# A change to a kernel

A Trainium2 kernel in Tile for eight cores. Each change is traced through the code before it is run; then its result is given, and at the end why.

## The inputs

From the reference program:

~~~python
kernel_name = 'mk_decoder_preln_d1_seqx_r8_fc74ea'
~~~

The reference program's inputs, by name, type and shape, before any split over the cores:

~~~text
x: bfloat16 [128, 64, 128]
ctx_1024: bfloat16 [128, 64, 128]
L0_attn_Wqkv: bfloat16 [128, 3072]
L0_attn_Wo: bfloat16 [1024, 128]
L0_attn_bo: bfloat16 [128]
L0_xattn_Wq: bfloat16 [128, 128]
L0_xattn_Wk: bfloat16 [128, 128]
L0_xattn_Wv: bfloat16 [128, 128]
L0_xattn_Wo: bfloat16 [128, 128]
L0_ffn_gate_w: bfloat16 [16, 128]
L0_ffn_gate_b: bfloat16 [16]
L0_ffn_We1: bfloat16 [16, 128, 64]
L0_ffn_be1: bfloat16 [16, 64]
L0_ffn_We2: bfloat16 [16, 64, 128]
L0_ffn_be2: bfloat16 [16, 128]
L0_ffn_We3: bfloat16 [16, 128, 64]
L0_ffn_be3: bfloat16 [16, 64]
L0_ffn_ws1: bfloat16 [128, 128]
L0_ffn_bs1: bfloat16 [128]
L0_ffn_ws2: bfloat16 [128, 128]
L0_ffn_bs2: bfloat16 [128]
L0_ffn_ws3: bfloat16 [128, 128]
L0_ffn_bs3: bfloat16 [128]
~~~

## The kernel

This version passes the check below.

~~~python
import math
import ml_dtypes
import numpy as np
from concourse import bass, mybir
from concourse.kernels.custom_comms.operand import get_peer_info
from concourse.libnrt import ArmIdentity
F32 = mybir.dt.float32
BF16 = mybir.dt.bfloat16
ACT = mybir.ActivationFunctionType
ALU = mybir.AluOpType
AX = mybir.AxisListType
NCORES = 8
NH = 2
HB = 8
HT = 512
NJ = 4
NEG = -1.0e9
def input_shard_spec():
    ax = ("core_a", "core_b", "hbm")
    return {"x": (ax, None, None), "ctx_1024": (ax, None, None)}
def _consts():
    bf = ml_dtypes.bfloat16
    p = np.arange(128)
    ident = np.eye(128, dtype=np.float32)
    pool = np.zeros((128, 16), np.float32)
    pool[p, (p // 64) * 8 + (p % 64) // 8] = 1.0 / 64.0
    hm = np.zeros((128, 4), np.float32)
    hm[p, (p // 8) % 4] = 1.0
    ca = np.concatenate([ident, pool, hm], axis=1).astype(bf)
    lm = np.zeros((128, 8, 2, 64), np.float32)
    for k in range(64):
        lm[k, :, :, k] = 1.0
    for h in range(16):
        lm[64 + h, h // 2, h % 2, :] = 1.0
    cm = np.zeros((128, 8, 64), np.float32)
    q = np.arange(64)
    cm[:64] = np.where(q[:, None] > q[None, :], NEG, 0.0)[:, None, :]
    cb = np.concatenate([lm.reshape(128, 1024), cm.reshape(128, 512)], axis=1).astype(bf)
    ce = np.zeros((16, 8, 2, 64), np.float32)
    for e in range(16):
        ce[e, e // 2, e % 2, :] = 1.0
    return ca, cb, ce.reshape(16, 1024).astype(bf)
def kernel(tc, ins, outs):
    nc = tc.nc
    ins = {k: v[tuple(slice(None) for _ in v.shape)] for k, v in ins.items()}
    out = outs[0][:, :, :].flatten().rearrange("(r h j p d) -> r h p j d", r=NCORES, h=NH, j=NJ, p=128)
    ca_np, cb_np, ce_np = _consts()
    ca_d = nc.inline_tensor(ca_np, name="cst_a")
    cb_d = nc.inline_tensor(cb_np, name="cst_b")
    ce_d = nc.inline_tensor(ce_np, name="cst_e")
    from contextlib import ExitStack
    with ExitStack() as es:
        cp = es.enter_context(tc.tile_pool(name="const", bufs=1))
        wp = es.enter_context(tc.tile_pool(name="work", bufs=2))
        pw = es.enter_context(tc.tile_pool(name="pwarm", bufs=1, space=bass.MemoryType.PSUM))
        pp = es.enter_context(tc.tile_pool(name="psum", bufs=7, space=bass.MemoryType.PSUM))
        def ps(dtype=F32):
            return pp.tile([128, 512 if dtype == F32 else 1024], dtype, tag="ps", name="ps")
        def ct(shape, dtype, name):
            return cp.tile(shape, dtype, name=name)
        def wt(shape, dtype, name):
            return wp.tile(shape, dtype, name=name)
        xr = ins["x"].flatten().rearrange("(h j p d) -> h p j d", h=NH, j=NJ, p=128)
        cr = ins["ctx_1024"].flatten().rearrange("(h j p d) -> h p j d", h=NH, j=NJ, p=128)
        xin = [ct([128, NJ, 128], BF16, f"xin{h}") for h in range(NH)]
        cin = [ct([128, NJ, 128], BF16, f"cin{h}") for h in range(NH)]
        ca = ct([128, 148], BF16, "ca")
        cb = ct([128, 1536], BF16, "cb")
        ce = ct([128, 1024], BF16, "ce")
        wqkv = ct([128, 3072], BF16, "wqkv")
        wo = ct([128, 8, 128], BF16, "wo")
        xw = ct([128, 4, 128], BF16, "xw")
        we1 = ct([128, 16, 64], BF16, "we1")
        we3 = ct([128, 16, 64], BF16, "we3")
        we2 = ct([128, 8, 128], BF16, "we2")
        ws1 = ct([128, 128], BF16, "ws1")
        ws3 = ct([128, 128], BF16, "ws3")
        ws2 = ct([128, 128], BF16, "ws2")
        gw = ct([16, 128], BF16, "gw")
        gb = ct([128, 16], BF16, "gb")
        bo = ct([1, 128], BF16, "bo")
        b13 = ct([18, 128], BF16, "b13")
        b2a = ct([128, 128], BF16, "b2a")
        nc.sync.dma_start(xin[0][:], xr[0])
        nc.scalar.preload_act_table_set("natural_log_exp_and_others")
        nc.scalar.dma_start(ca[:], ca_d[:, :])
        nc.sync.dma_start(wqkv[:, 0:1024], ins["L0_attn_Wqkv"][:, 0:1024])
        nc.scalar.dma_start(wqkv[:, 1024:2048], ins["L0_attn_Wqkv"][:, 1024:2048])
        nc.sync.dma_start(xin[1][:], xr[1])
        nc.sync.dma_start(wqkv[:, 2048:3072], ins["L0_attn_Wqkv"][:, 2048:3072])
        nc.sync.dma_start(wo[:], ins["L0_attn_Wo"].rearrange("(h p) d -> p h d", p=128))
        nc.gpsimd.dma_start(bo[:], ins["L0_attn_bo"].rearrange("(o d) -> o d", o=1))
        nc.gpsimd.dma_start(xw[:, 1, :], ins["L0_xattn_Wk"][:, :])
        nc.gpsimd.dma_start(xw[:, 2, :], ins["L0_xattn_Wv"][:, :])
        nc.gpsimd.dma_start(xw[:, 0, :], ins["L0_xattn_Wq"][:, :])
        nc.gpsimd.dma_start(xw[:, 3, :], ins["L0_xattn_Wo"][:, :])
        nc.sync.dma_start(cin[0][:], cr[0])
        nc.sync.dma_start(cin[1][:], cr[1])
        nc.sync.dma_start(cb[:], cb_d[:, :])
        nc.sync.dma_start(we1[:], ins["L0_ffn_We1"].rearrange("e d i -> d e i"))
        nc.sync.dma_start(we3[:], ins["L0_ffn_We3"].rearrange("e d i -> d e i"))
        nc.sync.dma_start(we2[:], ins["L0_ffn_We2"].rearrange("(a b) i d -> (b i) a d", b=2))
        nc.sync.dma_start(ws1[:], ins["L0_ffn_ws1"][:, :])
        nc.sync.dma_start(ws3[:], ins["L0_ffn_ws3"][:, :])
        nc.sync.dma_start(ws2[:], ins["L0_ffn_ws2"][:, :])
        nc.sync.dma_start(gw[:], ins["L0_ffn_gate_w"][:, :])
        nc.sync.dma_start(gb[:], ins["L0_ffn_gate_b"].rearrange("(o d) -> o d", o=1).broadcast_to([128, 16]))
        nc.vector.memset(b2a[:], 0.0)
        nc.gpsimd.memset(ce[:].bitcast(F32), 0.0)
        nc.sync.dma_start(ce[0:16, :], ce_d[:, :])
        nc.sync.dma_start(b13[0:8, :], ins["L0_ffn_be1"].rearrange("(a b) i -> a (b i)", b=2))
        nc.sync.dma_start(b13[8:16, :], ins["L0_ffn_be3"].rearrange("(a b) i -> a (b i)", b=2))
        nc.sync.dma_start(b13[16:17, :], ins["L0_ffn_bs1"].rearrange("(o d) -> o d", o=1))
        nc.sync.dma_start(b13[17:18, :], ins["L0_ffn_bs3"].rearrange("(o d) -> o d", o=1))
        nc.sync.dma_start(b2a[0:16, :], ins["L0_ffn_be2"][:, :])
        nc.sync.dma_start(b2a[16:17, :], ins["L0_ffn_bs2"].rearrange("(o d) -> o d", o=1))
        ident = ca[:, 0:128]
        poolm = ca[:, 128:144]
        ones = ct([1, 128], BF16, "ones")
        nc.vector.memset(ones[:], 1.0)
        mhalf = ct([128, NJ], F32, "mhalf")
        nc.vector.memset(mhalf[:], -0.5)
        vaug = [ct([128, HB, 8, 18], BF16, f"vaug{h}") for h in range(NH)]
        vapad = [ct([128, 8, HB, 32], BF16, f"vapad{h}") for h in range(NH)]
        cta = [ct([128, HT], BF16, f"cta{h}") for h in range(NH)]
        for h in range(NH):
            nc.gpsimd.memset(vapad[h][:].bitcast(F32), 0.0)
            nc.gpsimd.memset(vaug[h][:].bitcast(F32), 0.0)
            nc.gpsimd.memset(vaug[h][0:64, :, :, 8:9], 1.0)
            nc.gpsimd.memset(vaug[h][64:128, :, :, 17:18], 1.0)
            nc.gpsimd.memset(cta[h][:].bitcast(F32), 0.0)
            nc.gpsimd.memset(cta[h][0:17, :], 1.0)
        wqT = ct([128, 8, 128], BF16, "wqT")
        wkT = ct([128, 8, 128], BF16, "wkT")
        xwT = ct([128, 4, 128], BF16, "xwT")
        gwT = ct([128, 16], BF16, "gwT")
        b13T = ct([128, 18], F32, "b13T")
        def wprep_x():
            t = ps(BF16)
            for k in range(4):
                nc.tensor.transpose(t[:, k * 128:(k + 1) * 128], xw[:, k, :], ident)
            nc.scalar.copy(xwT[:], t[:, 0:512].rearrange("p (a b) -> p a b", a=4))
        def wprep_a():
            for dst, off in ((wqT, 0), (wkT, 1024)):
                t = ps(BF16)
                for k in range(8):
                    nc.tensor.transpose(t[:, k * 128:(k + 1) * 128], wqkv[:, off + k * 128: off + (k + 1) * 128], ident)
                nc.scalar.copy(dst[:], t[:].rearrange("p (a b) -> p a b", a=8))
        def wprep_f():
            t = ps(BF16)
            nc.tensor.transpose(t[:, 0:16], gw[:], ident[0:16, 0:16])
            nc.tensor.transpose(t[:, 32:50], b13[:], ident[0:18, 0:18])
            nc.vector.tensor_copy(gwT[:], t[:, 0:16])
            nc.vector.tensor_copy(b13T[:], t[:, 32:50])
        def layernorm(src, name, on_pool=False):
            st = wt([128, NJ, 6], F32, "st")
            mv = wt([128, NJ, 2], F32, "mv")
            for j in range(NJ):
                nc.vector.bn_stats(st[:, j, :], src[:, j, :])
            for j in range(NJ):
                nc.vector.bn_aggr(mv[:, j, :], st[:, j, :])
            rs = wt([128, NJ], F32, "rs")
            ve = wt([128, NJ], F32, "ve")
            nc.vector.tensor_scalar(ve[:], mv[:, :, 1], 1e-5, None, op0=ALU.add)
            if on_pool:
                nc.gpsimd.tensor_tensor(rs[:], ve[:], mhalf[:], op=ALU.pow)
            else:
                lv = wt([128, NJ], F32, "lv")
                nc.scalar.activation(lv[:], ve[:], ACT.Ln)
                nc.scalar.activation(rs[:], lv[:], ACT.Exp, scale=-0.5)
            xn = wt([128, NJ, 128], BF16, name)
            for j in range(NJ):
                nc.vector.tensor_scalar(xn[:, j, :], src[:, j, :], mv[:, j, 0:1], rs[:, j:j + 1],
                                        op0=ALU.subtract, op1=ALU.mult)
            return xn
        def transpose4(xn, name, engine):
            t = ps(BF16)
            for j in range(NJ):
                nc.tensor.transpose(t[:, j * 128:(j + 1) * 128], xn[:, j, :], ident)
            o = wt([128, HT], BF16, name)
            if engine == "act":
                nc.scalar.copy(o[:], t[:, 0:512])
            else:
                nc.vector.tensor_copy(o[:], t[:, 0:512])
            return o
        S = [dict() for _ in range(NH)]
        wbank = pw.tile([128, 512], F32, name="wbank")
        zero = ct([128, 512], BF16, "zero")
        nc.vector.memset(zero[:].bitcast(F32), 0.0)
        def warm(src=None, n=1):
            src = zero[:] if src is None else src
            if len(src.shape) > 2:
                names = "abcde"[:len(src.shape) - 1]
                src = src.rearrange("p " + " ".join(names) + " -> p (" + " ".join(names) + ")")
            for _ in range(n):
                nc.tensor.matmul(wbank[:], lhsT=zero[:, 0:128], rhs=src, start=True, stop=True)
        def ctx_prep(h):
            cT = transpose4(cin[h], "ctxT", "act")
            kt = ps()
            nc.tensor.matmul(kt[:], lhsT=xwT[:, 1, :], rhs=cT[:], start=True, stop=True)
            ks = wt([128, HT], BF16, "ks")
            nc.scalar.copy(ks[:], kt[:])
            km = wt([128, HB, 4, 64], BF16, "km")
            for m in range(4):
                nc.gpsimd.tensor_scalar(km[:, :, m, :], ks[:].rearrange("p (b t) -> p b t", b=HB),
                                        ca[:, 144 + m:145 + m], None, op0=ALU.mult)
            for half in range(2):
                vp = ps()
                for bb in range(4):
                    b = half * 4 + bb
                    for h2 in range(2):
                        nc.tensor.matmul(vp[h2 * 64:(h2 + 1) * 64, bb * 128:(bb + 1) * 128],
                                         lhsT=cT[:, b * 64:(b + 1) * 64], rhs=xwT[:, 2, :], start=True, stop=True)
                for h2 in range(2):
                    src = vp[h2 * 64:(h2 + 1) * 64, :].rearrange("p (b c t d) -> p (b c) t d", b=4, c=8, t=2)[:, :, h2, :]
                    dst = vaug[h][h2 * 64:(h2 + 1) * 64, half * 4:half * 4 + 4, :, h2 * 9:h2 * 9 + 8].rearrange(
                        "p b c d -> p (b c) d")
                    nc.scalar.copy(dst, src)
            S[h]["km"] = km
        def attn(h):
            xn = layernorm(xin[h], "xn")
            yield
            xT = transpose4(xn, "xnT", "act")
            pt = ps()
            for j in range(NJ):
                nc.tensor.matmul(pt[:, j * 16:(j + 1) * 16], lhsT=xn[:, j, :], rhs=poolm, start=True, stop=True)
            P = wt([128, 64], BF16, "P")
            nc.vector.tensor_copy(P[:], pt[:, 0:64])
            warm(xT[:])
            yield
            ap_ = ps()
            for k in range(8):
                nc.tensor.matmul(ap_[:, k * 64:(k + 1) * 64], lhsT=wqkv[:, k * 128:(k + 1) * 128], rhs=P[:],
                                 start=True, stop=True)
            ag = wt([128, 8, 64], BF16, "ag")
            nc.scalar.copy(ag[:], ap_[:].rearrange("p (a b) -> p a b", a=8))
            warm(xT[:])
            yield
            par = []
            for wi, (w, nm) in enumerate(((wkT, "pa"), (wqT, "ra"))):
                dst = wt([128, HB, 8, 2, 8], BF16, nm)
                banks = [ps(), ps()]
                for k in range(8):
                    for h2 in range(2):
                        nc.tensor.matmul(banks[h2][:, k * 64:(k + 1) * 64], lhsT=w[h2 * 64:(h2 + 1) * 64, k, :],
                                         rhs=ag[h2 * 64:(h2 + 1) * 64, k, :], start=True, stop=True)
                for h2 in range(2):
                    src = banks[h2][:].rearrange("p (k b i) -> p b k i", k=8, b=HB)
                    if h2 == 0 or wi == 0:
                        nc.scalar.copy(dst[:, :, :, h2, :], src)
                    else:
                        nc.vector.tensor_copy(dst[:, :, :, h2, :], src)
                par.append(dst)
            pa, ra = par
            warm(ag[:])
            yield
            s1 = ps()
            for b in range(HB):
                nc.tensor.matmul(s1[:, b * 64:(b + 1) * 64], lhsT=pa[:, b].rearrange("p k t i -> p (k t i)"),
                                 rhs=xT[:, b * 64:(b + 1) * 64], start=True, stop=True)
            s2 = ps()
            for b in range(HB):
                j, b2 = b // 2, b % 2
                nc.tensor.matmul(s2[b2 * 64:(b2 + 1) * 64, j * 128:(j + 1) * 128], lhsT=xT[:, b * 64:(b + 1) * 64],
                                 rhs=ra[:, b].rearrange("p k t i -> p (k t i)"), start=True, stop=True)
            yield
            def softmax(s, n, m, nm):
                mx = wt([128, n], F32, nm + "m")
                v = s[:].rearrange("p (n m) -> p n m", n=n)
                nc.vector.tensor_reduce(mx[:], v, axis=AX.X, op=ALU.max)
                d = wt([128, n, m], F32, nm + "d")
                nc.vector.tensor_tensor(d[:], v, mx[:].unsqueeze(2).broadcast_to([128, n, m]), op=ALU.subtract)
                e = wt([128, n, m], BF16, nm + "e")
                nc.scalar.activation(e[:], d[:], ACT.Exp)
                sm = wt([128, n], F32, nm + "s")
                nc.vector.tensor_reduce(sm[:], e[:], axis=AX.X, op=ALU.add)
                rc = wt([128, n], F32, nm + "r")
                nc.vector.reciprocal(rc[:], sm[:])
                return e, rc
            e1, r1 = softmax(s1, 8, 64, "a")
            e2, r2 = softmax(s2, 64, 8, "b")
            warm(ra[:, 0:4], 2)
            warm(e1[:], 2)
            p2 = wt([128, 64, 8], BF16, "p2")
            nc.vector.tensor_tensor(p2[:], e2[:], r2[:].unsqueeze(2).broadcast_to([128, 64, 8]), op=ALU.mult)
            yield
            def tr(src, nm):
                t = ps(BF16)
                for j in range(NJ):
                    nc.tensor.transpose(t[:, j * 128:(j + 1) * 128], src[:, j * 128:(j + 1) * 128], ident)
                o = wt([128, NJ, 128], BF16, nm)
                nc.scalar.copy(o[:], t[:, 0:512].rearrange("p (a b) -> p a b", a=NJ))
                return o
            p1T = tr(e1[:].rearrange("p n m -> p (n m)"), "p1T")
            p2T = tr(p2[:].rearrange("p n m -> p (n m)"), "p2T")
            yield
            warm(e2[:], 2)
            ub = [ps(), ps()]
            for j in range(NJ):
                for b2 in range(2):
                    r = slice(b2 * 64, (b2 + 1) * 64)
                    nc.tensor.matmul(ub[b2][:, j * 128:(j + 1) * 128], lhsT=xn[r, j, :], rhs=p1T[r, j, :],
                                     start=True, stop=True)
            uT = wt([128, 16, NJ, 2, 8], BF16, "uT")
            for b2 in range(2):
                src = ub[b2][:].rearrange("p (j h i) -> p h j i", j=NJ, h=16)
                nc.scalar.copy(uT[:, :, :, b2, :], src)
            yield
            warm(p1T[:], 1)
            va = ps()
            for hh in range(16):
                k, h2 = hh // 2, hh % 2
                nc.tensor.matmul(va[h2 * 64:(h2 + 1) * 64, k * 64:(k + 1) * 64],
                                 lhsT=wqkv[:, 2048 + hh * 64:2048 + (hh + 1) * 64],
                                 rhs=uT[:, hh].rearrange("p j t i -> p (j t i)"), start=True, stop=True)
            for h2 in range(2):
                r = slice(h2 * 64, (h2 + 1) * 64)
                for u in range(2):
                    src = va[r, :].rearrange("p (g u b i) -> p g u b i", g=4, u=2, b=HB)[:, :, u]
                    dst = vapad[h][r].rearrange("p (g u) b c -> p g u b c", u=2)[:, :, u, :, u * 16 + h2 * 8:u * 16 + h2 * 8 + 8]
                    nc.scalar.copy(dst, src)
            yield
            warm(uT[:, 0:8], 1)
            ys = wt([128, HB, 128], BF16, "ys")
            for half in range(2):
                y = ps()
                for bb in range(4):
                    b = half * 4 + bb
                    for u in range(2):
                        for g in range(4):
                            nc.tensor.matmul(y[g * 32:(g + 1) * 32, bb * 128:(bb + 1) * 128],
                                             lhsT=vapad[h][:, 2 * g + u, b, :], rhs=wo[:, 2 * g + u, :],
                                             start=(u == 0), stop=(u == 1), tile_position=(0, 32 * g))
                nc.vector.tensor_tensor(ys[:, half * 4:half * 4 + 4, :], y[:].rearrange("p (b d) -> p b d", b=4),
                                        r1[:, half * 4:half * 4 + 4].unsqueeze(2).broadcast_to([128, 4, 128]), op=ALU.mult)
            yield
            warm(p2T[:], 1)
            ao = ps()
            nc.tensor.matmul(ao[:], lhsT=ones[:], rhs=bo[:].unsqueeze(1).broadcast_to([1, 4, 128]), start=True, stop=False,
                             skip_group_check=True)
            for b in range(HB):
                j, b2 = b // 2, b % 2
                nc.tensor.matmul(ao[b2 * 64:(b2 + 1) * 64, j * 128:(j + 1) * 128],
                                 lhsT=p2T[:, j, b2 * 64:(b2 + 1) * 64], rhs=ys[:, b, :], start=False, stop=True,
                                 skip_group_check=True)
            x1 = wt([128, NJ, 128], F32, "x1")
            nc.vector.tensor_tensor(x1[:], ao[:].rearrange("p (j d) -> p j d", j=NJ), xin[h][:], op=ALU.add)
            S[h]["x1"] = x1
        def xattn(h):
            x1, km = S[h]["x1"], S[h]["km"]
            xn = layernorm(x1, "xn")
            yield
            xT = transpose4(xn, "xnT", "act")
            yield
            qp = ps()
            nc.tensor.matmul(qp[:], lhsT=xwT[:, 0, :], rhs=xT[:], start=True, stop=True)
            qT = wt([128, HT], BF16, "qT")
            nc.scalar.copy(qT[:], qp[:])
            yield
            cmask = cb[:, 1024:1536]
            pts = []
            for quad in range(2):
                banks = [ps() for _ in range(4)]
                for g in range(4):
                    for u in range(2):
                        nc.tensor.matmul(banks[g][:, u * 256:(u + 1) * 256],
                                         lhsT=cb[:, (2 * g + u) * 128:(2 * g + u + 1) * 128],
                                         rhs=cmask[:, quad * 256:(quad + 1) * 256],
                                         start=(u == 0), stop=False, skip_group_check=True)
                for bb in range(4):
                    b = quad * 4 + bb
                    for u in range(2):
                        for g in range(4):
                            r = slice(32 * g, 32 * g + 32)
                            nc.tensor.matmul(banks[g][:, u * 256 + bb * 64:u * 256 + (bb + 1) * 64],
                                             lhsT=km[r, b, 2 * u:2 * u + 2, :].rearrange("p t k -> p (t k)"),
                                             rhs=qT[r, b * 64:(b + 1) * 64],
                                             start=False, stop=True, skip_group_check=True, tile_position=(32 * g, 0))
                yield
                p = wt([128, 4, 2, 4, 64], BF16, "pt")
                for g in range(4):
                    nc.scalar.activation(p[:, g].rearrange("p u b q -> p (u b q)"), banks[g][:], ACT.Exp,
                                         scale=1.0 / math.sqrt(8.0))
                pts.append(p)
            yield
            conc = wt([128, NJ, 128], BF16, "conc")
            for quad in range(2):
                av = ps()
                for bb in range(4):
                    b = quad * 4 + bb
                    jj, b2 = bb // 2, bb % 2
                    for k in range(8):
                        g, u = k // 2, k % 2
                        nc.tensor.matmul(av[b2 * 64:(b2 + 1) * 64, jj * 144 + k * 18:jj * 144 + (k + 1) * 18],
                                         lhsT=pts[quad][:, g, u, bb, :], rhs=vaug[h][:, b, k, :], start=True, stop=True)
                v = av[:, 0:288].rearrange("p (n c) -> p n c", c=9)
                rc = wt([128, 32], F32, "rcx")
                nc.vector.reciprocal(rc[:], v[:, :, 8])
                nc.vector.tensor_tensor(conc[:, quad * 2:quad * 2 + 2, :].rearrange("p j (h d) -> p (j h) d", d=8),
                                        v[:, :, 0:8], rc[:].unsqueeze(2).broadcast_to([128, 32, 8]), op=ALU.mult)
            yield
            cT = transpose4(conc, "concT", "act")
            yield
            xo = ps()
            for j in range(NJ):
                nc.tensor.matmul(xo[:, j * 128:(j + 1) * 128], lhsT=cT[:, j * 128:(j + 1) * 128], rhs=xwT[:, 3, :],
                                 start=True, stop=True)
            x2 = wt([128, NJ, 128], F32, "x2")
            nc.vector.tensor_tensor(x2[:], xo[:].rearrange("p (j d) -> p j d", j=NJ), x1[:], op=ALU.add)
            S[h]["x2"] = x2
        gbe = ct([128, 16], F32, "gbe")
        eps_i = ct([128, 16], F32, "eps_i")
        def gate_const():
            for e in range(16):
                nc.gpsimd.memset(eps_i[:, e:e + 1], -e * 2.0 ** -26)
            nc.gpsimd.tensor_tensor(gbe[:], gb[:], eps_i[:], op=ALU.add)
        GJ = NH * NJ
        def gate(xTs):
            V = nc.vector
            gp = ps()
            for h in range(NH):
                while xTf[h] is None:
                    yield
                for j in range(NJ):
                    nc.tensor.matmul(gp[:, (h * NJ + j) * 16:(h * NJ + j + 1) * 16], lhsT=xTs[h][:, j * 128:(j + 1) * 128],
                                     rhs=gwT[:], start=True, stop=True)
            g3 = gp[:, 0:128].rearrange("p (j e) -> p j e", e=16)
            mx = wt([128, GJ], F32, "gmx")
            V.tensor_reduce(mx[:], g3, axis=AX.X, op=ALU.max)
            yield
            d = wt([128, GJ, 16], F32, "gd")
            V.tensor_tensor(d[:], g3, mx[:].unsqueeze(2).broadcast_to([128, GJ, 16]), op=ALU.subtract)
            P = nc.gpsimd
            th = wt([128, GJ, 16], F32, "gth")
            nc.scalar.activation(th[:], d[:], ACT.Tanh, scale=0.5)
            yield
            rd = wt([128, GJ, 16], F32, "grd")
            V.tensor_scalar(rd[:], th[:], -1.0, 1.0, op0=ALU.mult, op1=ALU.add)
            V.reciprocal(rd[:], rd[:])
            nm = wt([128, GJ, 16], F32, "gnm")
            P.tensor_scalar(nm[:], th[:], 1.0, None, op0=ALU.add)
            yield
            e = wt([128, GJ, 16], F32, "ge")
            P.tensor_tensor(e[:], nm[:], rd[:], op=ALU.mult)
            s8 = wt([128, GJ, 8], F32, "gs8")
            P.tensor_tensor(s8[:], e[:, :, 0:8], e[:, :, 8:16], op=ALU.add)
            s4 = wt([128, GJ, 4], F32, "gs4")
            P.tensor_tensor(s4[:], s8[:, :, 0:4], s8[:, :, 4:8], op=ALU.add)
            s2 = wt([128, GJ, 2], F32, "gs2")
            P.tensor_tensor(s2[:], s4[:, :, 0:2], s4[:, :, 2:4], op=ALU.add)
            sm = wt([128, GJ], F32, "gs")
            P.tensor_tensor(sm[:], s2[:, :, 0], s2[:, :, 1], op=ALU.add)
            yield
            rc = wt([128, GJ], F32, "gr")
            V.reciprocal(rc[:], sm[:])
            orig = wt([128, GJ, 16], F32, "gorig")
            P.tensor_tensor(orig[:], e[:], rc[:].unsqueeze(2).broadcast_to([128, GJ, 16]), op=ALU.mult)
            sc = wt([128, GJ, 16], F32, "gsc")
            P.tensor_tensor(sc[:], orig[:], gbe[:].unsqueeze(1).broadcast_to([128, GJ, 16]), op=ALU.add)
            yield
            v4 = sc[:].rearrange("p j (g c d) -> p (j g) c d", c=2, d=2)
            hi = wt([128, GJ * 4, 2], F32, "ghi")
            lo = wt([128, GJ * 4, 2], F32, "glo")
            V.tensor_tensor(hi[:], v4[:, :, :, 0], v4[:, :, :, 1], op=ALU.max)
            V.tensor_tensor(lo[:], v4[:, :, :, 0], v4[:, :, :, 1], op=ALU.min)
            t1 = wt([128, GJ * 4], F32, "gt1")
            t2 = wt([128, GJ * 4], F32, "gt2")
            t3 = wt([128, GJ * 4], F32, "gt3")
            V.tensor_tensor(t1[:], hi[:, :, 0], hi[:, :, 1], op=ALU.max)
            V.tensor_tensor(t2[:], hi[:, :, 0], hi[:, :, 1], op=ALU.min)
            V.tensor_tensor(t3[:], lo[:, :, 0], lo[:, :, 1], op=ALU.max)
            V.tensor_tensor(t2[:], t2[:], t3[:], op=ALU.max)
            gs = wt([128, GJ, 4], F32, "ggs")
            V.tensor_tensor(gs[:].rearrange("p j g -> p (j g)"), t1[:], t2[:], op=ALU.add)
            yield
            def second(v, nm):
                q4 = v.rearrange("p j (c d) -> p j c d", d=2)
                h_ = wt([128, GJ, 2], F32, nm + "h")
                l_ = wt([128, GJ, 2], F32, nm + "l")
                V.tensor_tensor(h_[:], q4[:, :, :, 0], q4[:, :, :, 1], op=ALU.max)
                V.tensor_tensor(l_[:], q4[:, :, :, 0], q4[:, :, :, 1], op=ALU.min)
                u1 = wt([128, GJ], F32, nm + "u")
                u2 = wt([128, GJ], F32, nm + "v")
                V.tensor_tensor(u1[:], h_[:, :, 0], h_[:, :, 1], op=ALU.min)
                V.tensor_tensor(u2[:], l_[:, :, 0], l_[:, :, 1], op=ALU.max)
                V.tensor_tensor(u1[:], u1[:], u2[:], op=ALU.max)
                return u1
            kth = second(gs[:], "gk")
            keep = wt([128, GJ, 4], F32, "gkeep")
            V.tensor_tensor(keep[:], gs[:], kth[:].unsqueeze(2).broadcast_to([128, GJ, 4]), op=ALU.is_ge)
            pen = wt([128, GJ * 4], F32, "gpen")
            V.tensor_scalar(pen[:], keep[:].rearrange("p j g -> p (j g)"), 1.0, 1.0e9, op0=ALU.subtract, op1=ALU.mult)
            yield
            ms = wt([128, GJ, 16], F32, "gms")
            V.tensor_tensor(ms[:].rearrange("p j (g c) -> p (j g) c", g=4), sc[:].rearrange("p j (g c) -> p (j g) c", g=4),
                            pen[:].unsqueeze(2).broadcast_to([128, GJ * 4, 4]), op=ALU.add)
            f1_ = wt([128, GJ, 4], F32, "gf1")
            f2_ = wt([128, GJ, 4], F32, "gf2")
            V.tensor_tensor(f1_[:].rearrange("p j g -> p (j g)"), t1[:], pen[:], op=ALU.add)
            V.tensor_tensor(f2_[:].rearrange("p j g -> p (j g)"), t2[:], pen[:], op=ALU.add)
            yield
            m2 = second(f1_[:], "gq")
            w2_ = wt([128, GJ, 2], F32, "gw2")
            V.tensor_tensor(w2_[:], f2_[:, :, 0:2], f2_[:, :, 2:4], op=ALU.max)
            w1_ = wt([128, GJ], F32, "gw1")
            V.tensor_tensor(w1_[:], w2_[:, :, 0], w2_[:, :, 1], op=ALU.max)
            V.tensor_tensor(m2[:], m2[:], w1_[:], op=ALU.max)
            yield
            sel = wt([128, GJ, 16], F32, "gsel")
            V.tensor_tensor(sel[:], ms[:], m2[:].unsqueeze(2).broadcast_to([128, GJ, 16]), op=ALU.is_ge)
            P.tensor_tensor(cmb[:], orig[:], sel[:], op=ALU.mult)
            yield
        cmb = ct([128, NH * NJ, 16], BF16, "gcmb")
        def gate_t():
            for h in range(NH):
                t = ps(BF16)
                for j in range(NJ):
                    nc.tensor.transpose(t[0:16, j * 128:(j + 1) * 128], cmb[:, h * NJ + j, :], ident)
                nc.scalar.copy(cta[h][0:16, :], t[0:16, 0:512])
        xTf = [None, None]
        hh0 = [[None] * 9 for _ in range(NH)]
        def f0(h):
            xn = layernorm(S[h]["x2"], "xn3", on_pool=True)
            yield
            xTf[h] = transpose4(xn, "xT3", "act")
            yield
        def f1(h):
            xT = xTf[h]
            for k in [8] + list(range(8)):
                w1 = we1[:, 2 * k:2 * k + 2, :].rearrange("p a b -> p (a b)") if k < 8 else ws1[:]
                w3 = we3[:, 2 * k:2 * k + 2, :].rearrange("p a b -> p (a b)") if k < 8 else ws3[:]
                c1 = k if k < 8 else 16
                c3 = 8 + k if k < 8 else 17
                h1 = ps()
                nc.tensor.matmul(h1[:], lhsT=w1, rhs=xT[:], start=True, stop=True)
                h3 = ps()
                nc.tensor.matmul(h3[:], lhsT=w3, rhs=xT[:], start=True, stop=True)
                s = wp.tile([128, HT], BF16, name="silu", bufs=4)
                nc.scalar.activation(s[:], h1[:], ACT.Silu, bias=b13T[:, c1:c1 + 1])
                hh = cp.tile([128, HT], BF16, name=f"hh{h}_{k}")
                if k % 3 == 1:
                    z = wp.tile([128, HT], BF16, name="z3", bufs=3)
                    nc.scalar.activation(z[:], h3[:], ACT.Identity, bias=b13T[:, c3:c3 + 1])
                    nc.gpsimd.tensor_tensor(hh[:], z[:], s[:], op=ALU.mult)
                else:
                    nc.vector.scalar_tensor_tensor(hh[:], h3[:], b13T[:, c3:c3 + 1], s[:], op0=ALU.add, op1=ALU.mult)
                hh0[h][k] = hh
                yield
        def f2(h):
            ct_ = cta[h]
            y = ps()
            for j in range(NJ):
                nc.tensor.matmul(y[:, j * 128:(j + 1) * 128], lhsT=ct_[:, j * 128:(j + 1) * 128], rhs=b2a[:],
                                 start=(j == 0), stop=False, skip_group_check=True)
            for j in range(NJ):
                nc.tensor.matmul(y[:, j * 128:(j + 1) * 128], lhsT=hh0[h][8][:, j * 128:(j + 1) * 128], rhs=ws2[:],
                                 start=False, stop=False, skip_group_check=True)
            yield
            for k in range(8):
                cx = ps()
                nc.tensor.matmul(cx[:], lhsT=ce[:, k * 128:(k + 1) * 128], rhs=ct_[:], start=True, stop=True)
                hh = wp.tile([128, HT], BF16, name="hhc", bufs=4)
                if k % 4 == 3:
                    nc.vector.tensor_tensor(hh[:], cx[:], hh0[h][k][:], op=ALU.mult)
                else:
                    cs = wp.tile([128, HT], BF16, name="cs", bufs=4)
                    nc.scalar.copy(cs[:], cx[:])
                    eng = nc.vector if k % 4 == 1 else nc.gpsimd
                    eng.tensor_tensor(hh[:], hh0[h][k][:], cs[:], op=ALU.mult)
                for j in range(NJ):
                    nc.tensor.matmul(y[:, j * 128:(j + 1) * 128], lhsT=hh[:, j * 128:(j + 1) * 128], rhs=we2[:, k, :],
                                     start=False, stop=(k == 7), skip_group_check=True)
                yield
            nc.vector.tensor_tensor(xo_[h][:], y[:].rearrange("p (j d) -> p j d", j=NJ), S[h]["x2"][:], op=ALU.add)
        xo_ = [ct([128, NJ, 128], BF16, f"xo{h}") for h in range(NH)]
        got = [nc.dram_tensor(f"got{h}", [NCORES - 1, HT, 128], BF16) for h in range(NH)]
        out_c = outs[0][:, :, :].flatten().rearrange("(r h p f) -> h p r f", r=NCORES, h=NH, p=128)
        def run(*gens):
            live = list(gens)
            n = 0
            while live:
                for e in list(live):
                    if e[0] > n and len(live) > 1:
                        continue
                    if next(e[1], live) is live:
                        live.remove(e)
                n += 1
        def pre():
            wprep_x()
            yield
            for h in range(NH):
                ctx_prep(h)
                yield
            wprep_f()
            gate_const()
            yield
        groups = [list(range(NCORES))]
        by_rank = {a.logical: a for a in (ArmIdentity(k, n=128) for k in range(128))}
        warm(n=8)
        wprep_a()
        run((0, attn(0)), (3, attn(1)), (6, pre()))
        run((0, xattn(0)), (3, xattn(1)))
        with tc.manual_schedule(engines={mybir.EngineType.PE}):
            f00 = f0(0)
            for _ in f00:
                pass
            run((0, gate(xTf)), (0, f0(1)), (0, f1(0)), (5, f1(1)))
            gate_t()
        def send(cc, h):
            nc.scalar.dma_start(out[0, h], xo_[h][:])
            for arm in tc.SwitchCoreId([mybir.EngineType.Pool, mybir.EngineType.SP], n=128):
                r = arm.logical % 8
                chip = [by_rank[arm.logical - r + k] for k in range(NCORES)]
                if r:
                    peer = get_peer_info(arm.pa, chip[0].pa)
                    cc.remote_dma(got[h][r - 1].rearrange("(j p) d -> p j d", p=128), xo_[h][:], remote_sem=cc.sems[h],
                                  pid=peer.peer_pid, routing_id=peer.peer_routing_id, dma_engine_mask=peer.peer_dma_mask)
                else:
                    total = sum(bin(get_peer_info(c.pa, arm.pa).peer_dma_mask).count("1") for c in chip[1:])
                    cc.wait_entry_barrier(synchronizes=[])
                    cc.wait_inc(cc.sems[h], total, acquire=[got[h][:]])
                    nc.sync.dma_start(out_c[h][:, 1:], got[h][:, :, :].flatten().rearrange("(r p f) -> p r f", p=128, f=512))
        with tc.collective(replica_groups=groups, shared_outs=[g[:] for g in got], sems=2) as cc:
            def tail(h):
                yield from f2(h)
                send(cc, h)
            run((0, tail(0)), (4, tail(1)))
~~~

## The check

Each version is built for the chip and then run in the instruction-level simulator with its race detector on. The run must end, and the outputs must be finite and agree with the reference within bounds. A version can fail by a data race, a semaphore race, a deadlock, NaN or inf, wrong values, a read of memory that it has not written, or a refusal by the build. The simulator fills memory that was never written with NaN and refuses most reads of bytes that still belong to an earlier tile. Tile gives a tile its slot at its first write; tiles of one tag take their slots in the order in which the code first writes them, while other ready work may be reordered; a deadlock over slots is found when the kernel is built.

## Change 1, to the kernel above

~~~diff
--- before.py
+++ after.py
@@ -377,7 +377,7 @@
                                              rhs=qT[r, b * 64:(b + 1) * 64],
                                              start=False, stop=True, skip_group_check=True, tile_position=(32 * g, 0))
                 yield
-                p = wt([128, 4, 2, 4, 64], BF16, "pt")
+                p = wp.tile([128, 4, 2, 4, 64], BF16, name="pt", bufs=4)
                 for g in range(4):
                     nc.scalar.activation(p[:, g].rearrange("p u b q -> p (u b q)"), banks[g][:], ACT.Exp,
                                          scale=1.0 / math.sqrt(8.0))
@@ -598,8 +598,8 @@
         by_rank = {a.logical: a for a in (ArmIdentity(k, n=128) for k in range(128))}
         warm(n=8)
         wprep_a()
-        run((0, attn(0)), (3, attn(1)), (6, pre()))
-        run((0, xattn(0)), (3, xattn(1)))
+        run((0, attn(0)), (0, attn(1)), (6, pre()))
+        run((0, xattn(0)), (0, xattn(1)))
         with tc.manual_schedule(engines={mybir.EngineType.PE}):
             f00 = f0(0)
             for _ in f00:
~~~

### Trace

1. Hunks.
 - Hunk 1: `p = wp.tile([128, 4, 2, 4, 64], BF16, name="pt", bufs=4)` replaces `wt(...)`. Tag `pt` goes from 2 to 4 slots; shape and dtype stay.
 - Hunk 2: `run((0, attn(0)), (0, attn(1)), (6, pre()))` and `run((0, xattn(0)), (0, xattn(1)))`. The halves now trace in lockstep instead of three trips apart. Touched: the order of first writes in `ps` (7 slots), and the two-slot work tags.

2. Space. One `pt` slot is 4·2·4·64·2 = 4096 bytes per partition, so growth is 8 KiB. A rough total:
 - const tiles about 69 KB, of which `hh{h}_{k}` 18·1024;
 - two-slot work tags about 87 KB;
 - `silu`, `z3`, `hhc`, `cs` 15 KB;
 - `pt` 16 KB.
 About 187 KB against roughly 208 KiB usable, which is not near the limit.

3. `run` by hand. At n=0, `e[0] > n` is false for both attn entries, so trip n traces attn(0) segment n, then attn(1) segment n. `pre` enters at n=6: `wprep_x` at 6, `ctx_prep(0)` at 7, `ctx_prep(1)` at 8, `wprep_f` at 9. Both attn generators end at n=10. All `vaug`, `km` and `xwT` writers are traced before the first xattn read, since the two `run` calls are consecutive.

4. attn work tags. Does any tag need more than two live tiles? Each half writes each of `xn`, `xnT`, `P`, `ag`, `pa`, `ra`, `ad`, `ae`, `bd`, `be`, `p2`, `p1T`, `p2T`, `uT`, `ys`, `x1` once. Lockstep gives half 0 one slot and half 1 the other. The third `xn` (xattn(0)) waits for attn(0)'s last read, `lhsT=xn[r, j, :]` into `ub`, which needs nothing from xattn. No cycle.

5. attn PSUM. Trip 3 takes four `banks` per half, each evacuated in the same segment. Trip 4 writes `s1`, `s2` of half 0 and then of half 1: four banks held over the yield. Trip 5 drains them in softmax; `warm` goes to `wbank`, not to `ps`. Peak four held across a yield, under 7.

6. xattn PSUM, trip 3. `banks = [ps() for _ in range(4)]` and the score matmuls are traced for half 0, then `yield`, then for half 1. That is 8 banks against 7 slots, while the reader `nc.scalar.activation(p[:, g]..., banks[g][:], ACT.Exp` is traced only at trip 4. Is this a cycle? Half 1's `banks[3]` waits for half 0's `banks[0]`. Its release needs half 0's exp for g=0, which needs half 0's matmuls (all ahead) and a `pt` slot (free). That exp writes no `ps` tile, so tag order does not hold it behind half 1's bank; it is ready work on ScalarE and can run first. No manual schedule encloses this `run`; `manual_schedule` opens later. The wait is satisfiable.

7. Trip 4. `ps` order: half 0 quad 1 (four banks), then half 1 quad 1 (four). Half 0 quad 1 has the three remaining quad 0 slots and needs a fourth from half 1's quad 0 exp, which depends on half 1's quad 0 matmuls, already supplied in step 6. Half 1 quad 1 takes the three left and one from half 0's quad 1 exp. That exp writes the third `pt`.

8. `pt` order: (0,q0), (1,q0), (0,q1), (1,q1). Would two slots have closed a loop? The third `pt` would wait for `av` of half 0 quad 0; that `av` is a `ps` tile ordered after half 1 quad 1's fourth bank, which waits for the exp writing the third `pt`: a cycle. With `bufs=4` each of the four tiles has its own slot, so the exp is never held. This breaks the loop.

9. Tail of xattn. Each half writes two `av` and two `rcx`; each is drained by the reciprocal and multiply right after it, and no later `ps` tile is needed. `conc`, `concT`, `qT` and `x2` occur once per half. `x1` keeps two slots until the final add.

10. Bank reuse. Half 1's `banks[3]` is written from row tile 96 and may sit where half 0's `banks[0]` sat. The first write waits for a release that follows the exp, and that exp followed all matmuls into the old bank, so the row tiles do not meet there. Within a bank, `start=(u == 0)` still precedes the `start=False` matmuls of that same tile. The PSUM page of the Trainium skill says a `first_mm` clears the whole bank on the quadrants written; no foreign group is open in it.

11. Later phases. Gate, `f0`, `f1` and the collective are unchanged; `st` and `mv` meet the same sequence of halves. Values are unaffected by trace order.

12. Weighing. The riskiest access is half 1's fourth score bank, the eighth of seven slots. It is closed by half 0's exp being ready independently, together with `bufs=4` on `pt`. If this reading fails, a slot deadlock at build would come first. Forecast: the version passes.

Verdict before the run: it passes the check (chance of passing: 81 in 100).

### Result

The version passed the check.

## Why change 1 passed

A near version deadlocked:

~~~text
concourse.bass_interp.DeadlockException: Deadlock detected!
Tile pt_1115 (needed by I-1116, InstActivation from kernel.py::382) is waiting for a slot of tag 'pt' (without tag= or offset=, a tile's tag is its name) of pool 'work' (bufs=2); all of that tag's slots are held by pt_1017, pt_1066.
Tile ps_1074 (needed by I-1081, InstMatmult from kernel.py::366) is waiting for a slot of tag 'ps' (without tag= or offset=, a tile's tag is its name) of pool 'psum' (bufs=7); all of that tag's slots are held by ps_1022, ps_1023, ps_1024, ps_1025, ps_1071, ps_1072, ps_1073.
If the tiles on a line above must be live at the same time, raise bufs= for their tag or give some of them another tag.
[cut]
~~~

From that version to this one:

~~~diff
--- before.py
+++ after.py
@@ -378,5 +378,5 @@
                                              start=False, stop=True, skip_group_check=True, tile_position=(32 * g, 0))
                 yield
-                p = wt([128, 4, 2, 4, 64], BF16, "pt")
+                p = wp.tile([128, 4, 2, 4, 64], BF16, name="pt", bufs=4)
                 for g in range(4):
                     nc.scalar.activation(p[:, g].rearrange("p u b q -> p (u b q)"), banks[g][:], ACT.Exp,
~~~

The place that could most easily break is the second quad of `xattn` in lockstep. `pp` has seven slots, but the two halves write eight score banks of that quad before either traces an exp that reads them.

The near version differs only in `p = wt([128, 4, 2, 4, 64], BF16, "pt")`, which gives `pt` two slots. Its message names both sides of the loop. `ps_1074`, by the order of the tile numbers after `pt_1066` the second half's fourth quad-1 bank, waits while `ps_1022` to `ps_1025` and `ps_1071` to `ps_1073` hold all seven slots. The first of those banks is freed by the exp that writes `pt_1115`, which waits for `pt_1017` or `pt_1066`. By the code, those are read by `lhsT=pts[quad][:, g, u, bb, :]` into `av`. `av` is itself a `ps` tile, first written after `ps_1074`, so the loop closes.

With `bufs=4` each of the four `pt` tiles has its own slot. The exp runs, frees a bank, and the fourth bank then `av` follow. The deciding rule, same-tag tiles are first written in code order, is stated in the check. In the kernel before the change, the offset `(3, xattn(1))` put the first half's `av` ahead of the second half's score banks. A build deadlock gives no program; the pass settles nothing about the chip.

The trace in hindsight. The forecast was right. Step 8 decided it: it named the loop through the third `pt`, the `av` bank and the second half's fourth quad-1 bank, and the near version's message shows the two waits at its ends. Step 7 counted the slots correctly: four banks of one half plus three of the other make the seven held. The result settles the doubt in step 6 that quad 0's eight banks on seven slots might lock, and the rough space sum of step 2. Step 6's reading that an exp may run ahead of a blocked bank is stated in the check, not guessed.

To carry over. When two generators are put in lockstep, follow a full slot tag through its reader to that reader's own output tag, and check whether freeing that output needs a later tile of the first tag.
